# A change to a kernel

A Trainium2 kernel in raw Bass. Each change is traced through the code before it is run; then its result is given, and at the end why.

## The inputs

From the reference program:

~~~python
kernel_name = 'mk_adaln_attn_ffn_d1_seqx_r8_472c04'
~~~

The reference program's inputs, by name, type and shape:

~~~text
x: float32 [8, 256, 128]
fside_Bx8_0: float32 [8, 8]
condB_sharedgateprob: float32 [8]
itok_B_0_2: int32 [8]
L0_cond_Wg: float32 [8, 128, 512]
L0_cond_Wu: float32 [8, 128, 512]
L0_cond_Wd: float32 [8, 512, 128]
L0_cond_Sg: float32 [128, 512]
L0_cond_Su: float32 [128, 512]
L0_cond_Sd: float32 [512, 128]
L0_attn_Wq: float32 [128, 128]
L0_attn_Wk: float32 [128, 128]
L0_attn_Wv: float32 [128, 128]
L0_attn_Wg: float32 [128, 128]
L0_attn_bg: float32 [128]
L0_attn_Wo: float32 [128, 128]
L0_attn_bo: float32 [128]
L0_attn_ln_gamma: float32 [128]
L0_attn_ln_beta: float32 [128]
L0_cond2_W1: float32 [128, 32]
L0_cond2_b1: float32 [32]
L0_cond2_v: float32 [32]
L0_ffn_in_proj_w: float32 [384, 128]
L0_ffn_in_proj_b: float32 [384]
L0_ffn_out_w: float32 [128, 128]
L0_ffn_out_b: float32 [128]
L0_ffn_ln1_g: float32 [128]
L0_ffn_ln1_b: float32 [128]
L0_ffn_router_w: float32 [8, 128]
L0_ffn_router_b: float32 [8]
L0_ffn_w1: float32 [8, 128, 128]
L0_ffn_b1: float32 [8, 128]
L0_ffn_w2: float32 [8, 128, 128]
L0_ffn_b2: float32 [8, 128]
L0_ffn_ln2_g: float32 [128]
L0_ffn_ln2_b: float32 [128]
~~~

## The kernel

This version passes the check below. Parts that the changes do not touch are left out, as marked.

~~~python
from contextlib import ExitStack
import numpy as np
import concourse.bass as bass
from concourse import mybir
ALU = mybir.AluOpType
ACT = mybir.ActivationFunctionType
AX = mybir.AxisListType
F32 = mybir.dt.float32
F32R = mybir.dt.float32r
BF16 = mybir.dt.bfloat16
I32 = mybir.dt.int32
U16 = mybir.dt.uint16
P = 128
B = 8
T = 256
JT = T // P
# ... lines 17 to 19 left out
H = 16
DH = P // H
E = 8
A = 32
QKV = 3 * P
GROUPS = 4
GT = 4
GC = GT * P
# ... lines 28 to 30 left out
LN_EPS = 1e-5
HEAD_SCALE = float(DH) ** -0.5
# ... lines 33 to 39 stand in the diff
          spread, gather, ident_in, masks, consts, big, out):
    qkvp_dram = nc.dram_tensor("qkvp_scratch", (P, B, JT, QKV + P), F32, kind="Internal").ap()
    x2_dram = nc.dram_tensor("x2_scratch", (P, B, T), F32, kind="Internal").ap()
    with ExitStack() as ctx:
        names = set()
        def sem(name):
            return ctx.enter_context(nc.semaphore(name))
# ... lines 47 to 49 left out
        def sb(name, cols_, dt=F32):
            assert name not in names
            names.add(name)
            size = cols_ * (2 if dt == BF16 else 4)
            t = nc.alloc_sbuf_tensor_at(name, [P, cols_], dt, offset=place["at"])
            place["at"] += (size + 63) // 64 * 64
            return t
        ident = sb("ident", P)
        row_bc = sb("row_bc", R_END)
        col = sb("col", C_B1 + E)
# ... lines 60 to 116 left out
        x2n = sb("x2n", T)
# ... lines 118 to 134 left out
        W = QKV + P
        place["at"] = weights_at
        att = [sb(f"att{j}", B * W) for j in range(JT)]
        x2_all = sb("x2_all", B * T)
        w1_raw = sb("w1_raw", E * P)
        w1_hi = sb("w1_hi", E * P, F32R)
        w1_lo = sb("w1_lo", E * P, F32R)
# ... lines 142 to 144 left out
        ring_dve = sb("ring_dve", 2 * B * P)
        ring_pool = sb("ring_pool", 2 * B * P)
# ... lines 147 to 149 left out
        resid = sb("resid", GROUPS * GC)
        hn = sb("hn", GROUPS * GC)
        assert place["at"] <= weights_end, (place["at"], weights_end)
        place["at"] = raw_at
        atn = sb("atn", 2 * GC)
# ... lines 155 to 160 stand in the diff
        r_gt = sb("r_gt", GT * E * E)
        r_eq = sb("r_eq", GT * E * E)
# ... lines 163 to 165 left out
        onehot = sb("onehot", GT * E)
        assert place["at"] <= raw_end
        place["at"] = raw_end
        hT = sb("hT", 2 * GC)
        hT_hi = sb("hT_hi", 2 * GC, F32R)
        hT_lo = sb("hT_lo", 2 * GC, F32R)
        he = sb("he", 2 * GC)
        zf = sb("zf", 2 * GC)
# ... lines 174 to 178 left out
        acc = bank("acc")
        r0, r1, r2 = bank("r0"), bank("r1"), bank("r2")
# ... lines 181 to 195 left out
        vb_ready, kv_done, state_done, qs_done = sem("vb_ready"), sem("kv_done"), sem("state_done"), sem("qs_done")
        cen_ready, cen_done, sq_done, var_ready = sem("cen_ready"), sem("cen_done"), sem("sq_done"), sem("var_ready")
        rstd_step, bc_ready, ln_step, wo_ready = sem("rstd_step"), sem("bc_ready"), sem("ln_step"), sem("wo_ready")
        x2_done, x2t_ready, pre_ready, at_done = sem("x2_done"), sem("x2t_ready"), sem("pre_ready"), sem("at_done")
        x2n_done, s_ready, masked, exp_done = sem("x2n_done"), sem("s_ready"), sem("masked"), sem("exp_done")
        pt_ready, pt_done, pooled_ready, plT_done = (
            sem(n) for n in ("pt_ready", "pt_done", "pooled_ready", "plT_done"))
        rn_step, pooled_done, qkv_ready, qkv_done = sem("rn_step"), sem("pooled_done"), sem("qkv_ready"), sem("qkv_done")
        x2n_sent, qkv_sent, mask_now_done, mask_step, cnt_done = (
# ... lines 205 to 221 stand in the diff
            at = (e * 3 + kind) * F + c * P
            return tile[:, at:at + P]
        def split_matmul(pe, dst, l_hi, l_lo, m_hi, m_lo, start, stop):
            pe.matmul(dst, l_hi, m_hi, start=start, stop=False)
            pe.matmul(dst, l_hi, m_lo, start=False, stop=False)
            return pe.matmul(dst, l_lo, m_hi, start=False, stop=stop)
        def att3(j):
            return att[j][:, :].rearrange("p (b c) -> p b c", c=W)
        def sc4(j):
            return sc[:, j * B * P:(j + 1) * B * P].rearrange("p (t s h) -> p t s h", s=B, h=H)
# ... lines 232 to 253 stand in the diff
                              att3(j)[:, :, 2 * P:3 * P].rearrange("p s (h d) -> p s h d", d=DH),
                              sc4(j)[:, t].unsqueeze(3).broadcast_to((P, B, H, DH)), ALU.mult).then_inc(done, 1)
        @block.sync
        def _(sp):
            sp.dma_start(x_sb[:, 0:T], xT[:, 0:T]).then_inc(ld_x0, 16)
            def load_expert(e):
                if e >= 2:
                    sp.wait_ge(w_lo_done, e - 1)
                    sp.wait_ge(wd_lo_pool, e - 1)
# ... lines 263 to 295 left out
            sp.wait_ge(down_done, B * UNITS)
            for j in range(JT):
                sp.dma_start(att[j][:, 0:LAST * W].rearrange("p (b c) -> p b c", c=W),
                             qkvp_dram[:, 0:LAST, j, :]).then_inc(ld_att[j], 16)
            sp.dma_start(w1_raw[:, :], moe_w1).then_inc(ld_f, 16)
            sp.dma_start(w2_sb[:, :], moe_w2).then_inc(ld_f, 16)
            sp.dma_start(b2_sb[0:E, :], moe_b2).then_inc(ld_f, 16)
            sp.dma_start(big_b[0:E, :].bitcast(U16), big).then_inc(ld_f, 16)
            sp.dma_start(x2_all[:, 0:LAST * T].rearrange("p (b c) -> p b c", c=T),
# ... lines 305 to 311 stand in the diff
            for i in range(2):
                sp.wait_ge(out_sent[i], 16 * GROUPS // 2)
        @block.gpsimd
        def _(pool):
# ... lines 316 to 334 left out
            def mask_of(pb):
                step = mask_step_of(pb)
                for k, kind in enumerate((sel_u, sel_l, sel_d)):
                    part = mask_now if k == 0 else mask_part
                    step(nc.gpsimd.tensor_tensor(part[:, :], masks_sb[:, k * JT * T:(k + 1) * JT * T],
                                                 kind[:, bass.ds(pb, 1)].broadcast_to((P, JT * T)), ALU.mult))
                    if k == 1:
                        step(nc.gpsimd.tensor_tensor(mask_now[:, :], mask_now[:, :], mask_part[:, :], ALU.add))
                nc.gpsimd.tensor_tensor(mask_now[:, :], mask_now[:, :], mask_part[:, :],
                                        ALU.add).then_inc(mask_now_done, 1)
            def mask_step_of(pb):
                k = [0]
                def step(ins):
                    k[0] += 1
                    ins.then_inc(mask_step, 1)
                    pool.wait_ge(mask_step, pb * 4 + k[0])
                return step
            pool.wait_ge(ld_masks, 16)
# ... lines 353 to 400 stand in the diff
                act.wait_ge(ld_w[e], 16)
                s = (e % 2) * 3 * F
                nc.scalar.activation(w_hi[:, e * 3 * F:(e * 3 + 2) * F], w_raw[:, s:s + 2 * F],
                                     ACT.Copy).then_inc(w_hi_done, 1)
            def split_x(b):
                nc.scalar.activation(x_hi[:, bass.ds(b % 2 * T, T)], x_sb[:, bass.ds(b * T, T)],
                                     ACT.Copy).then_inc(x_hi_done, 1)
# ... lines 408 to 413 left out
            def exponentials(pb):
                for j in range(JT):
                    act.wait_ge(masked, JT * pb + j + 1)
                    nc.scalar.activation(ex[:, j * T:(j + 1) * T], mk[:, j * T:(j + 1) * T], ACT.Exp,
                                         bias=mxn[:, j:j + 1], scale=-1.0,
                                         accum_out=ssum[:, j:j + 1]).then_inc(exp_done, 1)
            def chain(n, b, pb, last):
# ... lines 421 to 427 left out
                if n == 4:
                    nc.scalar.activation(qT[:, :], r1[:, 0:T], ACT.Copy, scale=HEAD_SCALE).then_inc(q_done, 1)
                    nc.scalar.activation(gT[:, :], r1[:, T:2 * T], ACT.Silu,
                                         bias=col[:, C_BG:C_BG + 1]).then_inc(gate_done, 1)
                if n == 5:
                    act.wait_ge(gate_done, b)
                    nc.scalar.activation(gammaT[:, :], gT[:, :], ACT.Copy,
                                         scale=col[:, C_GAMMA:C_GAMMA + 1]).then_inc(gammaT_done, 1)
                    nc.scalar.activation(betaT[:, :], gT[:, :], ACT.Copy,
                                         scale=col[:, C_BETA:C_BETA + 1]).then_inc(betaT_done, 1)
                if n == 8:
# ... lines 439 to 444 stand in the diff
                                         bias=small_sb[0:A, 0:1]).then_inc(at_done, 1)
                    act.wait_ge(x2t_ready, b)
                    nc.scalar.activation(x2n[:, :], r1[:, 0:T], ACT.Copy).then_inc(x2n_done, 1)
                if n == 17:
                    act.wait_ge(pooled_ready, b)
                    nc.scalar.activation(plT[:, :], r0[:, 0:T], ACT.Copy).then_inc(plT_done, 1)
# ... lines 451 to 491 left out
            def softmax_exp(g):
                j, a = g // 2, g * GC
                act.wait_ge(soft_step, 2 * g + 2)
                nc.scalar.activation(sc[:, a:a + GC], sc[:, a:a + GC], ACT.Exp, scale=HEAD_SCALE).then_inc(fexp_done, 1)
# ... lines 496 to 508 stand in the diff
                nc.scalar.activation(ohT_b[0:E, c], r2[0:E, :], ACT.Copy).then_inc(ohT_done, 1)
                nc.scalar.activation(ohT[0:E, c], r2[0:E, :], ACT.Copy).then_inc(ohT_done, 1)
            def expert_gelu(g, e):
                n = g * E + e
                act.wait_ge(fpre_ready, n + 1)
                if n >= 2:
# ... lines 515 to 535 stand in the diff
            dve.wait_ge(ld_small, 96)
            count = [0]
            def step(ins):
                count[0] += 1
                ins.then_inc(setup_dve_step, 1)
# ... lines 541 to 649 left out
            def chain(n, b, pb, last):
# ... lines 651 to 690 left out
                if n == 17:
# ... lines 692 to 699 left out
                    for j in range(JT):
                        dst = att[j][:, LAST * W:B * W] if last else stage[:, j * W:(j + 1) * W]
                        vec.tensor_scalar(dst[:, QKV:W], r2[:, j * P:(j + 1) * P], rn[:, JT + j:JT + j + 1],
                                          None, ALU.mult).then_inc(pooled_done, 1)
                if n == UNITS:
                    for j in range(JT):
                        dve.wait_ge(qkv_ready, JT * pb + j + 1)
                        dst = att[j][:, LAST * W:B * W] if last else stage[:, j * W:(j + 1) * W]
                        vec.scalar_tensor_tensor(out=dst[:, 0:QKV], in0=(r1, r2)[j][:, 0:QKV],
# ... lines 709 to 748 stand in the diff
                    def low_part():
# ... lines 750 to 781 left out
            dve.wait_ge(ld_const, 48)
# ... lines 783 to 797 stand in the diff
                n = GT * H
                mx = smx[:, g * n:(g + 1) * n].rearrange("p (t h) -> p t h", h=H)
# ... lines 800 to 806 stand in the diff
            def softmax_norm(g, natural, by_head, mx, sm):
                st = stepper(norm_step, 2 * g)
                dve.wait_ge(fexp_done, g + 1)
                st(vec.tensor_reduce(sm, by_head, AX.X, ALU.add))
                st(vec.reciprocal(mx, sm))
                vec.tensor_tensor(natural, natural, mx.unsqueeze(2).broadcast_to((P, GT, B, H)),
                                  ALU.mult).then_inc(p_done, 1)
            def values(g):
                dve.wait_ge(p_done, g + 1)
                if g >= 2:
# ... lines 817 to 830 stand in the diff
                    dve.wait_ge(stat_step, base + t + 1)
# ... lines 832 to 860 stand in the diff
                c = slice((g % 2) * GC, (g % 2 + 1) * GC)
                vec.tensor_tensor(hT_lo[:, c], hT[:, c], hT_hi[:, c].bitcast(F32), ALU.subtract).then_inc(hT_lo_done, 1)
            def route(g):
# ... lines 864 to 869 left out
                own = l3.unsqueeze(3).broadcast_to((P, GT, E, E))
# ... lines 871 to 881 left out
                st(vec.scalar_tensor_tensor(out=v3, in0=r_rank[:, :].rearrange("p (t e) -> p t e", e=E), scalar=2.0,
                                            in1=const[:, K_IDX:K_IDX + E].unsqueeze(1).broadcast_to((P, GT, E)),
                                            op0=ALU.is_lt, op1=ALU.mult))
                st(vec.tensor_reduce(r_max[:, :], v3, AX.X, ALU.max))
                if g >= 1:
                    dve.wait_ge(ohT_ready, g)
                vec.tensor_tensor(onehot[:, :].rearrange("p (t e) -> p t e", e=E), v3,
# ... lines 889 to 941 stand in the diff
            def gate_up(b, n, first):
                e, half = n // 2, n % 2
# ... lines 944 to 958 left out
            def down(before, b, m, first=False):
                e, half = m // 2, m % 2
# ... lines 961 to 1074 left out
            pe.wait_ge(ld_const, 48)
            with pe.Fori(1, B) as b:
# ... lines 1077 to 1083 stand in the diff
                for i in range(GT):
                    at = (g % 2) * GC + i * P
                    last = nc.tensor.transpose(pg[0][:, i * P:(i + 1) * P], atn[:, at:at + P], ident[:, :])
                last.then_inc(atT_ready, 1)
            def project_out(g):
                pe.wait_ge(ctx_done, g + 1)
                if g >= 1:
                    pe.wait_ge(y_done, g)
                for i in range(GT):
                    at = (g % 2) * GC + i * P
                    last = mmul(pg[1][:, i * P:(i + 1) * P], ctxT[:, at:at + P], projw[:, WOUT:WOUT + P],
                                start=True, stop=True)
# ... lines 1096 to 1102 stand in the diff
                                               ident[:, :])
                last.then_inc(hT_ready, 1)
            def router(g):
                pe.wait_ge(hT_done, g + 1)
                if g >= 1:
                    pe.wait_ge(ohT_done, 2 * g)
                for i in range(GT):
                    at = (g % 2) * GC + i * P
                    last = mmul(r2[:, i * E:(i + 1) * E], hT[:, at:at + P], projw[:, WROUTE:WROUTE + E],
                                start=True, stop=True)
                last.then_inc(logit_ready, 1)
            def turn_onehot(g):
                pe.wait_ge(onehot_done, g + 1)
                for i in range(GT):
                    last = nc.tensor.transpose(r2[0:E, i * P:(i + 1) * P], onehot[:, i * E:(i + 1) * E], ident[:, :])
                last.then_inc(ohT_ready, 1)
            def expert_in(g, e):
                n = g * E + e
                if n >= 2:
# ... lines 1122 to 1128 stand in the diff
                n = g * E + e
                pe.wait_ge(gelu_done, n + 1)
                for q in range(GT):
                    at = (n % 2) * GC + q * P
                    last = mmul((acc, r0)[g % 2][:, q * P:(q + 1) * P], he[:, at:at + P],
                                w2_sb[:, e * P:(e + 1) * P], start=False, stop=(e == E - 1 and q == GT - 1))
                last.then_inc(he_used, 1)
            def expert_bias(g):
                if g >= 2:
                    pe.wait_ge(z_done, g - 1)
                for q in range(GT):
# ... lines 1140 to 1174 stand in the diff
    p, m = np.arange(P)[:, None], np.arange(P)[None, :]
    spread = np.stack([(p == DH * (m // DH) + d) for d in range(DH)], 1).astype(np.float32)
    gather = np.stack([(p // DH == m // DH) & (m % DH == d) for d in range(DH)], 1).astype(np.float32)
# ... lines 1178 to 1186 left out
        at = j * P + np.arange(P)
# ... lines 1188 to 1194 left out
def kernel(x, fside_Bx8_0, condB_sharedgateprob, itok_B_0_2, **w):
# ... lines 1196 to 1202 left out
    arrays = {
        "xT": np.asarray(x).reshape(B * T, P).T,
        "experts": np.concatenate([gu[0], gu[1], wd], 2),
        "proj": np.concatenate([a["L0_attn_Wq"], a["L0_attn_Wk"], a["L0_attn_Wv"], a["L0_attn_Wg"], a["L0_attn_Wo"],
                                a["L0_cond2_W1"], a["L0_ffn_in_proj_w"].T, a["L0_ffn_out_w"].T,
                                a["L0_ffn_router_w"].T], 1),
# ... lines 1209 to 1215 stand in the diff
        "moe_b2": a["L0_ffn_b2"],
        "fside": np.asarray(fside_Bx8_0).reshape(1, -1),
# ... lines 1218 to 1228 left out
~~~

## The check

Each version is built for the chip and then run in the instruction-level simulator with its race detector on. The run must end, and the outputs must be finite and agree with the reference within bounds. A version can fail by a data race, a semaphore race, a deadlock, NaN or inf, wrong values, a read of memory that it has not written, or a refusal by the build. The simulator fills memory that was never written with NaN and refuses most reads of bytes that still belong to an earlier tile.

## Change 1, to the kernel above

~~~diff
--- before.py
+++ after.py
@@ -33,7 +33,7 @@
 BIG = 1e30
 MAGIC = 1597463007.0
 WQ, WK, WV, WGATE, WO, WPOOL, WIN, WOUT, WROUTE, WEND = np.cumsum([0, P, P, P, P, P, A, QKV, P, E]).tolist()
-C_BG, C_BO, C_GAMMA, C_BETA, C_B1 = 0, 1, 2, 3, 4
+C_BG, C_BO, C_GAMMA, C_BETA, C_G1, C_BT1, C_B1 = range(7)
 R_INB, R_OUTB, R_G1, R_B1, R_G2, R_B2, R_RB, R_END = np.cumsum([0, QKV, P, P, P, P, P, E]).tolist()
 K_DECAY, K_CNT, K_IDX, K_TRI, K_END = np.cumsum([0, 2 * T, 3 * JT, E, E * E]).tolist()
 def build(nc, xT, experts, proj, moe_w1, moe_w2, cols, small, rows, moe_b2, fside, prob, itok,
@@ -155,6 +155,8 @@
         ctxT = sb("ctxT", 2 * GC)
         stats = sb("stats", GT * 6)
         aggr = sb("aggr", GT * 2)
+        dev1, off1 = sb("dev1", GROUPS * GT), sb("off1", GROUPS * GT)
+        dev2, off2 = sb("dev2", GROUPS * GT), sb("off2", GROUPS * GT)
         nf = sb("nf", 4 * GT)
         nfi = sb("nfi", 2 * GT, I32)
         logit = sb("logit", GT * E)
@@ -205,17 +207,19 @@
             sem(n) for n in ("x2n_sent", "qkv_sent", "mask_now_done", "mask_step", "cnt_done"))
         ld_f, ld_x2, ld_att = sem("ld_f"), sem("ld_x2"), [sem(f"ld_att{j}") for j in range(JT)]
         x2_kept, w1_hi_done, w1_lo_done = sem("x2_kept"), sem("w1_hi_done"), sem("w1_lo_done")
-        prod_dve, sum_dve, prod_pool, read_pool, sum_pool, tree_pool = (
-            sem(n) for n in ("prod_dve", "sum_dve", "prod_pool", "read_pool", "sum_pool", "tree_pool"))
+        prod_dve, sum_dve, score_pool, sum_pool, tree_pool = (
+            sem(n) for n in ("prod_dve", "sum_dve", "score_pool", "sum_pool", "tree_pool"))
         soft_step, norm_step, fexp_done, p_done, resid_done = (
             sem(n) for n in ("soft_step", "norm_step", "fexp_done", "p_done", "resid_done"))
         atT_ready, ctx_done, proj_ready, y_done = sem("atT_ready"), sem("ctx_done"), sem("proj_ready"), sem("y_done")
-        stat_step, h_step, hT_ready, hT_done, hT_hi_done, hT_lo_done = (
-            sem(n) for n in ("stat_step", "h_step", "hT_ready", "hT_done", "hT_hi_done", "hT_lo_done"))
+        stat_step, dev1_done, normal1_done, h_step, hT_ready, hT_done, hT_hi_done, hT_lo_done = (
+            sem(n) for n in ("stat_step", "dev1_done", "normal1_done", "h_step", "hT_ready", "hT_done",
+                             "hT_hi_done", "hT_lo_done"))
         logit_ready, route_step, onehot_done = sem("logit_ready"), sem("route_step"), sem("onehot_done")
         ohT_ready, ohT_done, fpre_ready, gelu_done = (
             sem(n) for n in ("ohT_ready", "ohT_done", "fpre_ready", "gelu_done"))
-        he_used, z_done, fin_step, fin_done = (sem(n) for n in ("he_used", "z_done", "fin_step", "fin_done"))
+        he_used, z_done, dev2_done, normal2_done, base_done, fin_step, fin_done = (
+            sem(n) for n in ("he_used", "z_done", "dev2_done", "normal2_done", "base_done", "fin_step", "fin_done"))
         out_sent = [sem(f"out_sent{i}") for i in range(2)]
         block = ctx.enter_context(nc.Block())
         def w_part(tile, e, kind, c):
@@ -232,22 +236,40 @@
         def slot_of(ring, k):
             return ring[:, (k % 2) * B * P:(k % 2 + 1) * B * P]
         LAST = B - 1
-        EARLY = [(i % JT, i // JT) for i in range(JT * LAST)]
-        EARLY_DVE = 4
-        EARLY_SLOT = [7, 8, 8, 9, 10, 11, 12, 12, 13, 14, 15, 16, 16, 17]
+        EARLY_DVE = {7: [(0, 0), (0, 1)], 13: [(0, 5)], 15: [(0, 6)], 17: [(1, 0)]}
+        POOL_SCORES = [(0, 2), (0, 3), (0, 4), (1, 1), (1, 3), (1, None), (1, LAST)]
+        def pool_scores_before(g):
+            own = range(GT * (g % 2), GT * (g % 2) + GT)
+            return max([i + 1 for i, (j, t) in enumerate(POOL_SCORES) if j == g // 2 and (t is None or t in own)],
+                       default=0)
         POOL_VALUES = [[3], [1, 3], [1, 3], [1, 3]]
-        DVE_SUMS = [EARLY_DVE + 2 + sum(GT - len(x) for x in POOL_VALUES[:g + 1]) for g in range(GROUPS)]
-        BETWEEN = {(0, 3): [("h", 1)], (0, 5): [("onehot", 1)], (0, 7): [("values", 2)],
-                   (1, 3): [("h", 2)], (1, 5): [("onehot", 2)], (1, 7): [("values", 3)],
-                   (2, 3): [("h", 3)], (2, 5): [("onehot", 3)]}
+        sums_until = {}
+        BETWEEN = {(0, 2): ("turn_values", 1), (0, 3): ("project", 1), (0, 4): ("turn_h", 1),
+                   (0, 5): ("router", 1), (0, 6): ("turn_onehot", 1)}
+        for g in (1, 2):
+            BETWEEN.update({(g, 1): ("turn_values", g + 1), (g, 2): ("project", g + 1), (g, 4): ("turn_h", g + 1),
+                            (g, 5): ("router", g + 1), (g, 6): ("turn_onehot", g + 1)})
+        NORMAL_Z = {(2, 3): 0, (3, 2): 1, (3, 5): 2}
         HIGH_DVE = (13, 14)
-        def row_products(eng, slot, j, t, keys, done):
-            eng.tensor_tensor(slot[:, 0:keys * P].rearrange("p (s c) -> p s c", c=P), att3(j)[:, 0:keys, P:2 * P],
-                              att3(j)[:, t, 0:P].unsqueeze(1).broadcast_to((P, keys, P)), ALU.mult).then_inc(done, 1)
-        def column_products(eng, slot, j, done):
-            eng.tensor_tensor(slot[:, 0:LAST * P].rearrange("p (t c) -> p t c", c=P), att3(j)[:, 0:LAST, 0:P],
-                              att3(j)[:, LAST, P:2 * P].unsqueeze(1).broadcast_to((P, LAST, P)),
-                              ALU.mult).then_inc(done, 1)
+        def score_products(eng, slot, j, t, done):
+            keys = B if t == LAST else LAST
+            out3 = slot[:, 0:keys * P].rearrange("p (s c) -> p s c", c=P)
+            if t is None:
+                in0, in1 = att3(j)[:, 0:LAST, 0:P], att3(j)[:, LAST, P:2 * P]
+            else:
+                in0, in1 = att3(j)[:, 0:keys, P:2 * P], att3(j)[:, t, 0:P]
+            eng.tensor_tensor(out3, in0, in1.unsqueeze(1).broadcast_to((P, keys, P)), ALU.mult).then_inc(done, 1)
+        def scores_at(j, t):
+            if t is None:
+                return sc4(j)[:, 0:LAST, LAST, :]
+            return sc4(j)[:, t, 0:(B if t == LAST else LAST), :]
+        def wait_for_qk(eng, j, t):
+            if t is None or t == LAST:
+                eng.wait_ge(qkv_done, JT * B)
+            eng.wait_ge(ld_att[j], 16)
+        def x2_part(g):
+            b0 = GT * (g % 2)
+            return x2_all[:, :].rearrange("p (b j c) -> p b j c", b=B, c=P)[:, b0:b0 + GT, g // 2, :]
         def value_products(eng, slot, g, i, done):
             j, t = g // 2, GT * (g % 2) + i
             eng.tensor_tensor(slot.rearrange("p (s h d) -> p s h d", h=H, d=DH),
@@ -305,7 +327,7 @@
                          x2_dram[:, 0:LAST, :]).then_inc(ld_x2, 16)
             for g in range(GROUPS):
                 j, b0 = g // 2, GT * (g % 2)
-                sp.wait_ge(fin_done, g + 1)
+                sp.wait_ge(fin_done, g + 1 if g + 1 < GROUPS else g + GT)
                 sp.dma_start(out[b0:b0 + GT, j * P:(j + 1) * P, :].rearrange("b p c -> p b c"),
                              zf[:, (g % 2) * GC:(g % 2 + 1) * GC].rearrange("p (b c) -> p b c", c=P))\
                     .then_inc(out_sent[g % 2], 16)
@@ -353,48 +375,108 @@
             pool.wait_ge(kinds_done, 1)
             with pool.Fori(0, B) as pb:
                 query_states(pb)
+                mask_of(pb)
                 scale_norm(pb)
-                mask_of(pb)
-            for j in range(JT):
+            used = [0]
+            halved = [0]
+            def halve(out_ap, a, b_, done):
+                pool.wait_ge(tree_pool, halved[0])
+                nc.gpsimd.tensor_tensor(out_ap, a, b_, ALU.add).then_inc(done, 1)
+                if done is tree_pool:
+                    halved[0] += 1
+            def free_slot():
+                slot = slot_of(ring_pool, used[0])
+                used[0] += 1
+                return slot
+            def scores(i):
+                j, t = POOL_SCORES[i]
+                wait_for_qk(pool, j, t)
+                if i >= 2:
+                    pool.wait_ge(score_pool, i - 1)
+                slot = free_slot()
+                score_products(nc.gpsimd, slot, j, t, tree_pool)
+                halved[0] += 1
+                n = B if t == LAST else LAST
+                v = slot[:, 0:n * P].rearrange("p (a d) -> p a d", d=DH)
+                halve(v[:, :, 0:4], v[:, :, 0:4], v[:, :, 4:8], tree_pool)
+                halve(v[:, :, 0:2], v[:, :, 0:2], v[:, :, 2:4], tree_pool)
+                v = v.rearrange("p (s h) d -> p s h d", h=H)
+                halve(scores_at(j, t), v[:, :, :, 0], v[:, :, :, 1], score_pool)
+            def residual(g):
+                j, b0 = g // 2, GT * (g % 2)
+                pool.wait_ge(pooled_done, JT * B if g % 2 else JT * LAST)
                 pool.wait_ge(ld_att[j], 16)
-            used = 0
-            def free_slot():
-                if used >= 2:
-                    pool.wait_ge(read_pool, used - 1)
-                return slot_of(ring_pool, used)
-            for j, t in EARLY[EARLY_DVE:]:
-                row_products(nc.gpsimd, free_slot(), j, t, LAST, prod_pool)
-                used += 1
-            pool.wait_ge(x2n_done, B)
-            nc.gpsimd.tensor_copy(x2_all[:, LAST * T:B * T], x2n[:, :]).then_inc(x2_kept, 1)
-            pool.wait_ge(qkv_done, JT * B)
-            row_products(nc.gpsimd, free_slot(), 1, LAST, B, prod_pool)
-            used += 1
-            column_products(nc.gpsimd, free_slot(), 1, prod_pool)
-            used += 1
-            pool.wait_ge(pooled_done, JT * B)
-            summed = 0
-            for g in range(GROUPS):
-                j, b0 = g // 2, GT * (g % 2)
                 nc.gpsimd.tensor_tensor(resid[:, g * GC:(g + 1) * GC].rearrange("p (b c) -> p b c", c=P),
                                         att3(j)[:, b0:b0 + GT, QKV:W],
                                         row_bc[:, R_OUTB:R_OUTB + P].unsqueeze(1).broadcast_to((P, GT, P)),
                                         ALU.add).then_inc(resid_done, 1)
+            def values(g):
                 pool.wait_ge(p_done, g + 1)
-                if g == 0:
-                    pool.wait_ge(read_pool, used)
+                pool.wait_ge(score_pool, scored)
                 if g >= 2:
                     pool.wait_ge(atT_ready, g - 1)
-                for i in POOL_VALUES[g]:
-                    slot = slot_of(ring_pool, used)
-                    used += 1
+                for k, i in enumerate(POOL_VALUES[g]):
+                    before = sum(len(x) for x in POOL_VALUES[:g]) + k
+                    if before >= 1:
+                        pool.wait_ge(sum_pool, before)
+                    slot = free_slot()
                     value_products(nc.gpsimd, slot, g, i, tree_pool)
-                    for k, half in enumerate((4 * P, 2 * P, P)):
-                        pool.wait_ge(tree_pool, 3 * summed + k + 1)
-                        dst = slot[:, 0:half] if half > P else atn[:, (g % 2) * GC + i * P:(g % 2) * GC + (i + 1) * P]
-                        ins = nc.gpsimd.tensor_tensor(dst, slot[:, 0:half], slot[:, half:2 * half], ALU.add)
-                        ins.then_inc(tree_pool if half > P else sum_pool, 1)
-                    summed += 1
+                    halved[0] += 1
+                    halve(slot[:, 0:4 * P], slot[:, 0:4 * P], slot[:, 4 * P:8 * P], tree_pool)
+                    halve(slot[:, 0:2 * P], slot[:, 0:2 * P], slot[:, 2 * P:4 * P], tree_pool)
+                    at = (g % 2) * GC + i * P
+                    halve(atn[:, at:at + P], slot[:, 0:P], slot[:, P:2 * P], sum_pool)
+            def rows4(buf, g):
+                return buf[:, g * GC:(g + 1) * GC].rearrange("p (b c) -> p b c", c=P)
+            def row4(at):
+                return row_bc[:, at:at + P].unsqueeze(1).broadcast_to((P, GT, P))
+            def scale_h(g):
+                pool.wait_ge(hT_ready, g + 1)
+                nc.gpsimd.tensor_tensor(rows4(hn, g), rows4(hn, g), row4(R_G1), ALU.mult).then_inc(h_step, 1)
+                pool.wait_ge(h_step, 2 * g + 1)
+                nc.gpsimd.tensor_tensor(rows4(hn, g), rows4(hn, g), row4(R_B1), ALU.add).then_inc(h_step, 1)
+            def base(g):
+                pool.wait_ge(ld_x2, 16)
+                pool.wait_ge(x2_kept, 1)
+                x4 = x2_part(g)
+                nc.gpsimd.tensor_tensor(x4, x4, row4(R_B2), ALU.add).then_inc(base_done, 1)
+            def finish(g):
+                z3 = rows4(zf, g % 2)
+                pool.wait_ge(normal2_done, GT * (g + 1))
+                nc.gpsimd.tensor_tensor(z3, z3, row4(R_G2), ALU.mult).then_inc(fin_step, 1)
+                pool.wait_ge(fin_step, g + 1)
+                pool.wait_ge(base_done, g + 1)
+                nc.gpsimd.tensor_tensor(z3, z3, x2_part(g), ALU.add).then_inc(fin_done, 1)
+            scored = 0
+            for i in range(4):
+                scores(i)
+            scored = 4
+            pool.wait_ge(w1_hi_done, 1)
+            nc.gpsimd.tensor_tensor(w1_lo[:, :], w1_raw[:, :], w1_hi[:, :].bitcast(F32), ALU.subtract).then_inc(w1_lo_done, 1)
+            residual(0)
+            values(0)
+            residual(1)
+            scores(4)
+            scored = 5
+            values(1)
+            scores(5)
+            scores(6)
+            scored = 7
+            scale_h(0)
+            residual(2)
+            residual(3)
+            pool.wait_ge(x2n_done, B)
+            nc.gpsimd.tensor_copy(x2_all[:, LAST * T:B * T], x2n[:, :]).then_inc(x2_kept, 1)
+            scale_h(1)
+            values(2)
+            for g in range(GROUPS):
+                base(g)
+            scale_h(2)
+            values(3)
+            finish(0)
+            scale_h(3)
+            finish(1)
+            finish(2)
         @block.scalar
         def _(act):
             def split_weights(e):
@@ -439,6 +521,9 @@
                     act.wait_ge(cen_ready, b)
                     nc.scalar.activation(cenT[:, :], r1[:, 0:T], ACT.Copy).then_inc(cen_done, 1)
                     nc.scalar.activation(sqT[:, :], r1[:, 0:T], ACT.Square).then_inc(sq_done, 1)
+                if n == 10 and last:
+                    act.wait_ge(ld_f, 64)
+                    nc.scalar.activation(w1_hi[:, :], w1_raw[:, :], ACT.Copy).then_inc(w1_hi_done, 1)
                 if n == 13:
                     act.wait_ge(pre_ready, b)
                     nc.scalar.activation(atT[0:A, :], r2[0:A, 0:T], ACT.Tanh,
@@ -496,13 +581,26 @@
             def values_copy(g):
                 act.wait_ge(atT_ready, g + 1)
                 nc.scalar.activation(ctxT[:, (g % 2) * GC:(g % 2 + 1) * GC], pg[0][:, :], ACT.Copy).then_inc(ctx_done, 1)
+            def normal_h(g):
+                act.wait_ge(dev1_done, 2 * g + 2)
+                for t in range(GT):
+                    k, c = g * GT + t, slice(g * GC + t * P, g * GC + t * P + P)
+                    nc.scalar.activation(hn[:, c], hn[:, c], ACT.Identity, bias=off1[:, k:k + 1],
+                                         scale=dev1[:, k:k + 1]).then_inc(normal1_done, 1)
             def h_copy(g):
                 act.wait_ge(hT_ready, g + 1)
                 if g >= 2:
                     act.wait_ge(fpre_ready, E * (g - 1))
-                nc.scalar.activation(hT_hi[:, (g % 2) * GC:(g % 2 + 1) * GC], r1[:, :], ACT.Copy)\
-                    .then_inc(hT_hi_done, 1)
-                nc.scalar.activation(hT[:, (g % 2) * GC:(g % 2 + 1) * GC], r1[:, :], ACT.Copy).then_inc(hT_done, 1)
+                c = slice((g % 2) * GC, (g % 2 + 1) * GC)
+                for dst, done in ((hT, hT_done), (hT_hi, hT_hi_done)):
+                    nc.scalar.activation(dst[:, c], r1[:, :], ACT.Identity, bias=col[:, C_BT1:C_BT1 + 1],
+                                         scale=col[:, C_G1:C_G1 + 1]).then_inc(done, 1)
+            def normal_z(g):
+                act.wait_ge(dev2_done, 2 * g + 2)
+                for t in range(GT):
+                    k, c = g * GT + t, slice((g % 2) * GC + t * P, (g % 2) * GC + t * P + P)
+                    nc.scalar.activation(zf[:, c], zf[:, c], ACT.Identity, bias=off2[:, k:k + 1],
+                                         scale=dev2[:, k:k + 1]).then_inc(normal2_done, 1)
             def onehot_copy(g):
                 act.wait_ge(ohT_ready, g + 1)
                 c = slice((g % 2) * GC, (g % 2 + 1) * GC)
@@ -515,21 +613,30 @@
                     act.wait_ge(he_used, n - 1)
                 nc.scalar.activation(he[:, (n % 2) * GC:(n % 2 + 1) * GC], pu[n % 2][:, :], ACT.Gelu,
                                      bias=col[:, C_B1 + e:C_B1 + e + 1]).then_inc(gelu_done, 1)
-            act.wait_ge(ld_f, 64)
-            nc.scalar.activation(w1_hi[:, :], w1_raw[:, :], ACT.Copy).then_inc(w1_hi_done, 1)
             softmax_exp(0)
             softmax_exp(1)
             values_copy(0)
-            softmax_exp(2)
-            values_copy(1)
+            normal_h(0)
             h_copy(0)
-            softmax_exp(3)
             onehot_copy(0)
             for g in range(GROUPS):
                 for e in range(E):
                     expert_gelu(g, e)
-                    for what, to in BETWEEN.get((g, e), ()):
-                        {"values": values_copy, "h": h_copy, "onehot": onehot_copy}[what](to)
+                    what, to = BETWEEN.get((g, e - 1), (None, None))
+                    if what == "turn_values":
+                        values_copy(to)
+                    if what == "turn_h":
+                        h_copy(to)
+                    if what == "turn_onehot":
+                        onehot_copy(to)
+                    if BETWEEN.get((g, e)) == ("turn_h", g + 1):
+                        normal_h(g + 1)
+                    if (g, e) == (0, 7):
+                        softmax_exp(2)
+                        softmax_exp(3)
+                    if (g, e) in NORMAL_Z:
+                        normal_z(NORMAL_Z[g, e])
+            normal_z(GROUPS - 1)
         @block.vector
         def _(dve):
             vec = nc.vector
@@ -709,40 +816,27 @@
                                                  scalar=rn[:, JT + j:JT + j + 1], in1=row_bc[:, R_INB:R_INB + QKV],
                                                  op0=ALU.mult, op1=ALU.add).then_inc(qkv_done, 1)
             made = [0]
-            taken = [0]
             def free_slot():
                 if made[0] >= 2:
                     dve.wait_ge(sum_dve, made[0] - 1)
                 return slot_of(ring_dve, made[0])
-            def sum_own(dst, width, **kw):
+            def sum_own(dst, src):
                 made[0] += 1
                 dve.wait_ge(prod_dve, made[0])
-                vec.tensor_reduce(dst, width(slot_of(ring_dve, made[0] - 1)), AX.X, ALU.add).then_inc(sum_dve, 1)
-            def sum_pooled(dst, width):
-                taken[0] += 1
-                dve.wait_ge(prod_pool, taken[0])
-                vec.tensor_reduce(dst, width(slot_of(ring_pool, taken[0] - 1)), AX.X, ALU.add).then_inc(read_pool, 1)
-            def heads(n):
-                return lambda slot: slot[:, 0:n * P].rearrange("p (s h d) -> p s h d", h=H, d=DH)
-            def early_scores(i):
-                j, t = EARLY[i]
-                dst = sc4(j)[:, t, 0:LAST, :]
-                if i == 0:
-                    for k in range(JT):
-                        dve.wait_ge(ld_att[k], 16)
-                if i < EARLY_DVE:
-                    row_products(vec, free_slot(), j, t, LAST, prod_dve)
-                    sum_own(dst, heads(LAST))
-                else:
-                    sum_pooled(dst, heads(LAST))
+                vec.tensor_reduce(dst, src, AX.X, ALU.add).then_inc(sum_dve, 1)
+            def scores(j, t):
+                wait_for_qk(dve, j, t)
+                slot = free_slot()
+                score_products(vec, slot, j, t, prod_dve)
+                keys = B if t == LAST else LAST
+                sum_own(scores_at(j, t), slot[:, 0:keys * P].rearrange("p (s h d) -> p s h d", h=H, d=DH))
             def batch(b, first=False, last=False):
                 for n in range(UNITS + 1):
                     if not first:
                         chain(n, b, b - 1, last)
                     if last:
-                        for i, at in enumerate(EARLY_SLOT):
-                            if at == n:
-                                early_scores(i)
+                        for j, t in EARLY_DVE.get(n, ()):
+                            scores(j, t)
                     if n == UNITS:
                         break
                     ahead = not first and n in (9, 10, 14, 15)
@@ -783,15 +877,6 @@
             with dve.Fori(1, B) as b:
                 batch(b)
             batch(B, last=True)
-            def last_scores():
-                dve.wait_ge(qkv_done, JT * B)
-                row_products(vec, free_slot(), 0, LAST, B, prod_dve)
-                sum_own(sc4(0)[:, LAST], heads(B))
-                column_products(vec, free_slot(), 0, prod_dve)
-                sum_own(sc4(0)[:, 0:LAST, LAST, :], heads(LAST))
-            def last_scores_pooled():
-                sum_pooled(sc4(1)[:, LAST], heads(B))
-                sum_pooled(sc4(1)[:, 0:LAST, LAST, :], heads(LAST))
             def softmax(g):
                 natural = sc4(g // 2)[:, GT * (g % 2):GT * (g % 2) + GT]
                 by_head = natural.rearrange("p t s h -> p t h s")
@@ -800,7 +885,8 @@
                 sm = ssm[:, g * n:(g + 1) * n].rearrange("p (t h) -> p t h", h=H)
                 st = stepper(soft_step, 2 * g)
                 dve.wait_ge(sum_dve, made[0])
-                dve.wait_ge(read_pool, taken[0])
+                if pool_scores_before(g):
+                    dve.wait_ge(score_pool, pool_scores_before(g))
                 st(vec.tensor_reduce(mx, by_head, AX.X, ALU.max))
                 st(vec.tensor_tensor(natural, natural, mx.unsqueeze(2).broadcast_to((P, GT, B, H)), ALU.subtract))
                 return natural, by_head, mx, sm
@@ -817,14 +903,16 @@
                     dve.wait_ge(atT_ready, g - 1)
                 for i in range(GT):
                     if i not in POOL_VALUES[g]:
-                        value_products(vec, free_slot(), g, i, prod_dve)
+                        slot = free_slot()
+                        value_products(vec, slot, g, i, prod_dve)
                         at = (g % 2) * GC + i * P
-                        sum_own(atn[:, at:at + P], lambda slot: slot.rearrange("p (s c) -> p c s", c=P))
+                        sum_own(atn[:, at:at + P], slot.rearrange("p (s c) -> p c s", c=P))
+                sums_until[g] = made[0]
             norm_steps = [0]
-            def norm(src, last_use, g_row, b_row, done, before):
-                if last_use:
-                    dve.wait_ge(*last_use)
+            def row_norm(src, dev, off, done):
                 base = norm_steps[0]
+                if base:
+                    dve.wait_ge(stat_step, base)
                 for t in range(GT):
                     vec.bn_stats(stats[:, t * 6:t * 6 + 6], src[:, t * P:(t + 1) * P]).then_inc(stat_step, 1)
                 for t in range(GT):
@@ -832,29 +920,22 @@
                     vec.bn_aggr(aggr[:, 2 * t:2 * t + 2], stats[:, t * 6:t * 6 + 6]).then_inc(stat_step, 1)
                 base += 2 * GT
                 dve.wait_ge(stat_step, base)
-                var = aggr[:, :].rearrange("p (t k) -> p t k", k=2)[:, :, 1]
+                mean, var = (aggr[:, :].rearrange("p (t k) -> p t k", k=2)[:, :, k] for k in range(2))
                 r = rsqrt(stepper(stat_step, base), var, LN_EPS, nf, nfi, GT)
+                vec.tensor_copy(dev, r).then_inc(done, 1)
+                vec.scalar_tensor_tensor(out=off, in0=mean, scalar=-1.0, in1=r, op0=ALU.mult,
+                                         op1=ALU.mult).then_inc(done, 1)
                 norm_steps[0] = base + RSTEPS
-                for t in range(GT):
-                    c = slice(t * P, t * P + P)
-                    vec.scalar_tensor_tensor(out=src[:, c], in0=src[:, c], scalar=aggr[:, 2 * t:2 * t + 1],
-                                             in1=row_bc[:, g_row:g_row + P], op0=ALU.subtract,
-                                             op1=ALU.mult).then_inc(done, 1)
-                for t in range(GT):
-                    c = slice(t * P, t * P + P)
-                    dve.wait_ge(done, before + t + 1)
-                    vec.scalar_tensor_tensor(out=src[:, c], in0=src[:, c], scalar=r[:, t:t + 1],
-                                             in1=row_bc[:, b_row:b_row + P], op0=ALU.mult,
-                                             op1=ALU.add).then_inc(done, 1)
-                return done, before + 2 * GT
-            used = [None]
             def attention_out(g):
                 h = hn[:, g * GC:(g + 1) * GC]
                 dve.wait_ge(proj_ready, g + 1)
                 dve.wait_ge(resid_done, g + 1)
+                if g >= 1:
+                    dve.wait_ge(dev1_done, 2 * g)
                 vec.tensor_tensor(h, pg[1][:, :], resid[:, g * GC:(g + 1) * GC], ALU.add).then_inc(y_done, 1)
                 dve.wait_ge(y_done, g + 1)
-                used[0] = norm(h, used[0], R_G1, R_B1, h_step, 2 * GT * g)
+                k = slice(g * GT, (g + 1) * GT)
+                row_norm(h, dev1[:, k], off1[:, k], dev1_done)
             def h_low_part(g):
                 dve.wait_ge(hT_hi_done, g + 1)
                 dve.wait_ge(hT_done, g + 1)
@@ -889,53 +970,72 @@
                                   r_max[:, :].unsqueeze(2).broadcast_to((P, GT, E)),
                                   ALU.is_equal).then_inc(onehot_done, 1)
                 dve.wait_ge(onehot_done, g + 1)
-            def finish(g):
-                z = zf[:, (g % 2) * GC:(g % 2 + 1) * GC]
+            def z_of(g):
+                return zf[:, (g % 2) * GC:(g % 2 + 1) * GC]
+            def take_sum(g):
                 dve.wait_ge(he_used, E * (g + 1))
+                dve.wait_ge(h_step, 2 * g + 2)
                 if g >= 2:
                     dve.wait_ge(out_sent[g % 2], 16)
-                vec.tensor_tensor(z, (acc, r0)[g % 2][:, :], hn[:, g * GC:(g + 1) * GC], ALU.add).then_inc(z_done, 1)
+                vec.tensor_tensor(z_of(g), (acc, r0)[g % 2][:, :], hn[:, g * GC:(g + 1) * GC], ALU.add).then_inc(z_done, 1)
+            def second_norm(g):
                 dve.wait_ge(z_done, g + 1)
-                used[0] = norm(z, used[0], R_G2, R_B2, fin_step, 2 * GT * g)
-                dve.wait_ge(*used[0])
-                b0 = GT * (g % 2)
-                x4 = x2_all[:, :].rearrange("p (b j c) -> p b j c", b=B, c=P)[:, b0:b0 + GT, g // 2, :]
-                z3 = z.rearrange("p (b c) -> p b c", c=P)
-                vec.tensor_tensor(z3, z3, x4, ALU.add).then_inc(fin_done, 1)
-            last_scores()
+                dve.wait_ge(dev1_done, 2 * GROUPS if g >= 2 else 2 * g + 4)
+                if g >= 1:
+                    dve.wait_ge(dev2_done, 2 * g)
+                k = slice(g * GT, (g + 1) * GT)
+                row_norm(z_of(g), dev2[:, k], off2[:, k], dev2_done)
+            def finish_last():
+                g = GROUPS - 1
+                dve.wait_ge(base_done, GROUPS)
+                z3 = z_of(g).rearrange("p (b c) -> p b c", c=P)
+                for t in range(GT):
+                    dve.wait_ge(normal2_done, GT * g + t + 1)
+                    vec.tensor_tensor(z3[:, t], z3[:, t], row_bc[:, R_G2:R_G2 + P], ALU.mult).then_inc(fin_step, 1)
+                    if t >= 1:
+                        dve.wait_ge(fin_step, g + t)
+                        vec.tensor_tensor(z3[:, t - 1], z3[:, t - 1], x2_part(g)[:, t - 1], ALU.add).then_inc(fin_done, 1)
+                dve.wait_ge(fin_step, g + GT)
+                vec.tensor_tensor(z3[:, GT - 1], z3[:, GT - 1], x2_part(g)[:, GT - 1], ALU.add).then_inc(fin_done, 1)
+            scores(0, None)
             s0 = softmax(0)
+            scores(0, LAST)
+            softmax_norm(0, *s0)
+            values(0)
             s1 = softmax(1)
-            softmax_norm(0, *s0)
-            last_scores_pooled()
-            values(0)
+            attention_out(0)
             softmax_norm(1, *s1)
-            s2 = softmax(2)
-            values(1)
-            softmax_norm(2, *s2)
-            attention_out(0)
-            s3 = softmax(3)
-            dve.wait_ge(w1_hi_done, 1)
-            vec.tensor_tensor(w1_lo[:, :], w1_raw[:, :], w1_hi[:, :].bitcast(F32), ALU.subtract).then_inc(w1_lo_done, 1)
+            scores(1, 2)
             h_low_part(0)
             route(0)
-            softmax_norm(3, *s3)
+            values(1)
+            scores(1, 4)
             attention_out(1)
-            values(2)
+            scores(1, 5)
+            scores(1, 6)
             h_low_part(1)
             route(1)
-            values(3)
-            dve.wait_ge(ld_x2, 16)
-            dve.wait_ge(x2_kept, 1)
-            finish(0)
+            s2 = softmax(2)
+            s3 = softmax(3)
+            softmax_norm(2, *s2)
+            values(2)
+            softmax_norm(3, *s3)
+            take_sum(0)
             attention_out(2)
+            second_norm(0)
             h_low_part(2)
             route(2)
-            finish(1)
+            values(3)
+            take_sum(1)
             attention_out(3)
+            second_norm(1)
             h_low_part(3)
             route(3)
-            finish(2)
-            finish(3)
+            take_sum(2)
+            second_norm(2)
+            take_sum(3)
+            second_norm(3)
+            finish_last()
         @block.tensor
         def _(pe):
             mmul = nc.tensor.matmul
@@ -1077,7 +1177,7 @@
                 batch(b)
             batch(B, last=True)
             def turn_values(g):
-                pe.wait_ge(sum_dve, DVE_SUMS[g])
+                pe.wait_ge(sum_dve, sums_until[g])
                 pe.wait_ge(sum_pool, sum(len(x) for x in POOL_VALUES[:g + 1]))
                 if g >= 1:
                     pe.wait_ge(ctx_done, g)
@@ -1096,7 +1196,7 @@
                 last.then_inc(proj_ready, 1)
             def turn_h(g):
                 for i in range(GT):
-                    pe.wait_ge(h_step, 2 * GT * g + GT + i + 1)
+                    pe.wait_ge(normal1_done, GT * g + i + 1)
                     if g >= 1 and i == 0:
                         pe.wait_ge(hT_done, g)
                     last = nc.tensor.transpose(r1[:, i * P:(i + 1) * P], hn[:, g * GC + i * P:g * GC + (i + 1) * P],
@@ -1122,7 +1222,11 @@
                     pe.wait_ge(gelu_done, n - 1)
                 c = slice(e * P, (e + 1) * P)
                 own = slice((g % 2) * GC, (g % 2 + 1) * GC)
+                if e == 0:
+                    pe.wait_ge(hT_lo_done, g + 1)
                 split_matmul(pe, pu[n % 2][:, :], w1_hi[:, c], w1_lo[:, c], hT_hi[:, own], hT_lo[:, own], True, False)
+                if e == 0:
+                    pe.wait_ge(ohT_done, 2 * g + 2)
                 mmul(pu[n % 2][:, :], big_b[0:E, c], ohT_b[0:E, own],
                      start=False, stop=True).then_inc(fpre_ready, 1)
             def expert_out(g, e):
@@ -1140,35 +1244,26 @@
                     at = (g % 2) * GC + q * P
                     mmul((acc, r0)[g % 2][:, q * P:(q + 1) * P], ohT[0:E, at:at + P], b2_sb[0:E, :],
                          start=(q == 0), stop=False)
-            def experts(g):
-                pe.wait_ge(ohT_done, 2 * g + 2)
-                pe.wait_ge(hT_lo_done, g + 1)
-                expert_in(g, 0)
+            def between(what, g):
+                {"turn_values": turn_values, "project": project_out, "turn_h": turn_h, "router": router,
+                 "turn_onehot": turn_onehot}[what](g)
+            turn_values(0)
+            project_out(0)
+            turn_h(0)
+            router(0)
+            turn_onehot(0)
+            pe.wait_ge(w1_lo_done, 1)
+            expert_in(0, 0)
+            for g in range(GROUPS):
                 expert_bias(g)
                 for e in range(E):
                     if e + 1 < E:
                         expert_in(g, e + 1)
+                    elif g + 1 < GROUPS:
+                        expert_in(g + 1, 0)
                     expert_out(g, e)
-                    for what, to in BETWEEN.get((g, e), ()):
-                        if what == "values":
-                            turn_values(to)
-                            project_out(to)
-                        if what == "h":
-                            turn_h(to)
-                            router(to)
-                        if what == "onehot":
-                            turn_onehot(to)
-            pe.wait_ge(ld_f, 64)
-            turn_values(0)
-            project_out(0)
-            turn_values(1)
-            project_out(1)
-            turn_h(0)
-            router(0)
-            turn_onehot(0)
-            pe.wait_ge(w1_lo_done, 1)
-            for g in range(GROUPS):
-                experts(g)
+                    if (g, e) in BETWEEN:
+                        between(*BETWEEN[g, e])
 def bfloat16_bits(constant):
     return (constant.astype(np.float32).view(np.uint32) >> 16).astype(np.uint16)
 def shape_constants():
@@ -1209,7 +1304,8 @@
         "moe_w1": a["L0_ffn_w1"].transpose(2, 0, 1).reshape(P, E * P),
         "moe_w2": a["L0_ffn_w2"].transpose(2, 0, 1).reshape(P, E * P),
         "cols": np.concatenate([a["L0_attn_bg"][:, None], a["L0_attn_bo"][:, None], a["L0_attn_ln_gamma"][:, None],
-                                a["L0_attn_ln_beta"][:, None], a["L0_ffn_b1"].T], 1),
+                                a["L0_attn_ln_beta"][:, None], a["L0_ffn_ln1_g"][:, None], a["L0_ffn_ln1_b"][:, None],
+                                a["L0_ffn_b1"].T], 1),
         "small": np.stack([a["L0_cond2_b1"], a["L0_cond2_v"]], 1),
         "rows": np.concatenate([a["L0_ffn_in_proj_b"], a["L0_ffn_out_b"], a["L0_ffn_ln1_g"], a["L0_ffn_ln1_b"],
                                 a["L0_ffn_ln2_g"], a["L0_ffn_ln2_b"], a["L0_ffn_router_b"]])[None],
~~~

### Trace

1. Diff, in order.
- `C_G1`, `C_BT1` enter `col`; `C_B1` moves to 6.
- New tiles `dev1/off1/dev2/off2`, 16 columns each.
- Semaphores: `prod_pool`, `read_pool` go; `score_pool`, `dev1_done`, `normal1_done`, `dev2_done`, `normal2_done`, `base_done` come.
- Score schedules and helpers are rewritten.
- SP: last `fin_done` target becomes `g + GT`.
- Pool: `mask_of` moves before `scale_norm`; score trees, `w1_lo`, `scale_h`, `base`, `finish`.
- ACT: `w1_hi` moves into chain unit 10; `normal_h`, `normal_z`; `h_copy` applies gain and bias.
- DVE: new order, `row_norm`, `take_sum`, `finish_last`.
- PE: `sums_until`, `turn_h` on `normal1_done`, one expert ahead; `pe.wait_ge(ld_f, 64)` is gone.
- Host: `cols` gains two columns.

2. Columns and space. `cols` is concatenated bg, bo, gamma, beta, ln1_g, ln1_b, b1: indices 0 to 5, then 6. `col` goes from 12 to 14 columns, 48 to 56 bytes, both padded to 64. The new tiles add 4 × 64 = 256 bytes. The space total cannot be formed here; growth is small.

3. Score coverage. j=0: DVE early 0, 1, 5, 6; Pool 2, 3, 4; DVE None and LAST. j=1: DVE early 0; Pool 1, 3, None, 7; DVE 2, 4, 5, 6. All are made once. `pool_scores_before` gives 2, 3, 6, 7, matching the positions in `POOL_SCORES`. Softmax therefore reads no unwritten score.

4. Pool ring. Uses 0–3 are scores, 4 is values(0), 5 is scores(4), 6–7 values(1), 8–9 scores(5), (6). Does scores(6), slot 1, overwrite use 7 before its last halving has read? It waits only `score_pool` 5. Between them scores(5) waits on `tree_pool` increments of Pool instructions issued after that halving, and each Q7 core handles its own 16 partitions in sequence; the Trainium skill's GPSIMD page says a core starts N+1 as it finishes its share of N. Use 8 reuses slot 0 after `sum_pool` 2 was waited in values(1). `tree_pool` counts: product 1, halvings 2 and 3, next product 4, matching `halved`. Closed.

5. Removed `ld_f` wait on PE. `w2_sb`, `b2_sb`, `big_b` are first read after `pe.wait_ge(w1_lo_done, 1)`. Pool raises that after `w1_hi_done`, which ACT raises after `ld_f` 64. Closed by the chain. SP loads `ld_f` after `down_done`, so the old weights are dead in that region.

6. `h_copy` now writes `hT` first and `hT_hi` second. Of the two copies' counters `turn_h(1)` waits only `hT_done` 1; may it overwrite `r1` while the `hT_hi` copy still reads? PE has earlier issued `expert_in(0, 0)`, which waits `hT_lo_done` 1, and `h_low_part(0)` waits `hT_hi_done` 1. For groups 2 and 3, `expert_in(g - 1, 0)` precedes likewise. Closed.

7. `hn` chain. DVE writes it and raises `y_done`; ACT `normal_h` waits `dev1_done` 2g+2; PE waits `normal1_done` 4g+i+1; Pool `scale_h` waits `hT_ready` g+1 and raises `h_step` twice; `take_sum` waits `h_step` 2g+2. Ordered, with Pool the only raiser of `h_step`.

8. `row_norm` reuse. `second_norm(0)` waits `dev1_done` 4 although attention_out(2) has taken it toward 6. Its `bn_aggr` rewrites `aggr`, which the `off` instruction reads. `bn_aggr` waits `stat_step` from a `bn_stats` issued after that `off` on the same engine; the Trainium skill calls the Vector queue strict FIFO, and says the next operation does not start until the pipe empties unless it is not held. Both work on the same start partitions, and a completion of a later instruction is waited for. No fault follows from this.

9. Deadlock trips. Group 0: PE does turn_values(1) after expert_out(0,2), project after 3, turn_h after 4, router after 5, turn_onehot after 6. ACT does `values_copy(1)` after gelu (0,3), normal_h(1) after (0,4), h_copy(1) after (0,5), onehot_copy(1) after (0,7), then `softmax_exp(2)`. expert_in(1,0) needs `ohT_done` 4, raised after gelu (0,7), whose input expert_in(0,7) was issued already. DVE softmax(2) needs `score_pool` 6, raised before Pool reaches scale_h(0). Middle: turn_values(3) at (2,1) needs Pool values(3), after scale_h(2), which needs `hT_ready` 3 from (1,4). End: take_sum(2) needs `out_sent[0]`, from finish(0), from normal_z(0) at (2,3), from second_norm(0). No cycle.

10. The tail. Pool `finish(g)` runs for g = 0, 1, 2: multiply raising `fin_step`, `pool.wait_ge(fin_step, g + 1)`, add raising `fin_done`. DVE `finish_last` raises the same two semaphores: `ALU.mult).then_inc(fin_step, 1)` and `dve.wait_ge(fin_step, g + t)` with g = 3, so targets 4, 5, 6, 7. Does something order DVE's part after finish(2)? Its waits are `base_done` 4 and `normal2_done` 13 and up. finish(2) waits `normal2_done` 12. Those are ACT increments, which say nothing of Pool's progress. Earlier, take_sum(3) waits `out_sent[1]` 16, which covers finish(1) and no more.

11. Consequence by number. After finish(1), `fin_step` is 2. Suppose Pool's finish(2) multiply lags. DVE multiplies t=0 and t=1 bring it to 4, so `dve.wait_ge(fin_step, 4)` can pass with the wrong pair. Pool's `wait_ge(fin_step, 3)` can likewise be met by DVE's t=0 increment, ahead of its own multiply. SP's `wait_ge(fin_done, 3)` for group 2 can be met by fin_done 2 plus DVE's first add, sending `zf` slot 0 before finish(2) adds x2. Only the last target, 7, needs all increments: 3 + 4.

12. Is a favourable timing enough to close it? finish(2) can start after normal_z(2) at gelu (3,5), earlier than normal_z(3) after (3,7). That is likelihood, not an edge between Pool and DVE. Waits that different increments can meet remain on `fin_step` and `fin_done`.

13. Weighing. Scores, `hn`, weights and the experts' pipeline close with named waits. The tail's shared counters, raised by two unordered engines, do not, whatever order a run happens to take. The forecast is a semaphore race on `fin_step` or `fin_done` near the end; values would probably still come out right on the usual timing.

Verdict before the run: it fails with a semaphore race (chance of passing: 9 in 100).

### Result

The version failed with a semaphore race.

~~~text
SemaphoreRace: DVE (I-2265) increments semaphore 222:fin_step from 3 to 4 and is not ordered after Pool (I-528)'s wait for it >= 3, which can be met by Pool (I-526) (incremented it to 3) and also by this update: on hardware the wait may pass after either.
~~~

## Trying a fix

Steps 10 and 11 found it: DVE's I-2265 raises `fin_step` from 3 to 4 unordered after Pool's I-528 wait for 3, met by Pool's I-526. `fin_done` has the same slip for SP. One DVE wait for finish(2)'s `fin_done`, before `finish_last` raises either, must supply both orders.

~~~diff
--- before.py
+++ after.py
@@ -989,4 +989,5 @@
                 g = GROUPS - 1
                 dve.wait_ge(base_done, GROUPS)
+                dve.wait_ge(fin_done, g)
                 z3 = z_of(g).rearrange("p (b c) -> p b c", c=P)
                 for t in range(GT):
~~~

With g = 3, Pool alone supplies the three counted `fin_done` increments, the third after its `fin_step` wait. DVE's increments then follow that wait, and follow every increment counted by SP's waits for 1 to 3. Targets 4 to 7 stay right. No cycle appears: finish(2) needs only `normal2_done` 12 and `base_done` 3, both independent of `finish_last`. The remaining risk is a later fault in the tail or a value error; most of the run already preceded the message. Chance of passing: 91 in 100.

The patched version passed the check.

The pass confirms that the one wait orders both counters. The patched version was not run on a chip. The patch cures the race but adds more order than needed: group 3's first multiply uses the other half of `zf` and no longer overlaps `finish(2)`. Separate counters for `finish_last`, with its own waits and SP's last wait moved to them and their targets recounted, would keep that overlap.

The forecast's "finish(2) needs only `normal2_done` 12 and `base_done` 3" is false: Pool first issues `scale_h(3)`, which waits for `hT_ready` 4, and `finish(1)`. Neither depends on `finish_last`.

## Why change 1 failed

The rule is that a wait must not be open to an increment that comes after neither the wait nor the increments it counts. Before the change DVE alone ran every `finish`, so one engine's order covered both counters.

A chip could be harmed. By the code, SP could send group 2 before its add, and Pool could pass its wait early; engines synchronize only through semaphores (the Trainium skill, Architecture). Not run.

The trace in hindsight. The forecast was right, for the right cause. Steps 10 and 11 decided it: two unordered engines raise `fin_step`, with Pool's target 3 named.

Step 11 is loose in one place: "DVE multiplies t=0 and t=1 bring it to 4, so `dve.wait_ge(fin_step, 4)` can pass with the wrong pair". That target is meant as 3 + 1; with Pool lagging, 2 + 2 reaches 4, but DVE's own t=0 is then already among the two, so its wait is still met after the multiply it needs. Harm lies in Pool's wait for 3 and SP's for `fin_done` 3, which step 11 also gives.

The pass of the patched version settles, for the checker, the score coverage, ring reuse and deadlock questions of steps 3 to 9. Step 5 rested partly on left-out lines, those that raise `down_done`; the SP lines it uses are printed.

Step 10's "Those are ACT increments" holds for `normal2_done` only. Pool raises `base_done`, but in `base(g)`, before any `finish`, so the conclusion stands.

To carry over. When part of a loop's work moves to another engine, check whether the moved instructions still raise the old engine's counter, and whether any wait on that counter can be met by an increment that is ordered after neither the wait nor the increments it counts.
